# Start-up work of the Swin block kernel redistributed between the Vector, Scalar and Pool engines: K masking, ones columns of the value buffer, late weight products, one statistics step

A Trainium2 kernel in raw Bass, reviewed for correctness before it was run.

## The reference

~~~python
import numpy as np
import jax
import jax.numpy as jnp
def _softmax(x, axis=-1):
    return jax.nn.softmax(x, axis=axis)
def _gelu(x):
    return jax.nn.gelu(x, approximate=True)
def _silu(x):
    return jax.nn.silu(x)
def _sigmoid(x):
    return jax.nn.sigmoid(x)
def _layernorm(x, axis=-1, eps=1e-05):
    m = jnp.mean(x, axis=axis, keepdims=True)
    v = jnp.var(x, axis=axis, keepdims=True)
    return (x - m) / jnp.sqrt(v + eps)
def _scatter_add(tgt, idx, src, axis=0):
    return tgt.at[idx].add(src)
def _segment_sum(src, seg, n):
    return jax.ops.segment_sum(src, seg, n)
kernel_name = 'mk_conv_seq_d1_conv_nchw256_r4_8aa79f'
def setup_inputs(seed: int=0):
    np.random.seed(seed)
    _w = jnp.asarray
    def _rec_inputs():
        import jax
        import jax.numpy as jnp
        _gk = jax.random.key(seed)
        x = -0.0003929 + 0.9999 * jax.random.normal(jax.random.fold_in(_gk, 1), (16, 64, 16, 16), jnp.float32)
        return x
    x = _rec_inputs()
    def _L0_conv_setup():
        import jax, jax.numpy as jnp
        import numpy as np
        C = 64
        HEADS = 8
        WIN = 8
        SHIFT = 4
        HIDDEN = int(C * 4.0)
        EPS = 1e-06
        def _ln2d(x, g, b):
            mu = jnp.mean(x, axis=1, keepdims=True)
            var = jnp.mean(jnp.square(x - mu), axis=1, keepdims=True)
            xh = (x - mu) * jax.lax.rsqrt(var + EPS)
            return xh * g[None, :, None, None] + b[None, :, None, None]
        def _window_partition(x, win):
            b, c, h, w = x.shape
            x = x.reshape(b, c, h // win, win, w // win, win)
            x = jnp.transpose(x, (0, 2, 4, 3, 5, 1))
            return x.reshape(-1, win * win, c)
        def _window_reverse(windows, win, h, w, b):
            c = windows.shape[-1]
            x = windows.reshape(b, h // win, w // win, win, win, c)
            x = jnp.transpose(x, (0, 5, 1, 3, 2, 4))
            return x.reshape(b, c, h, w)
        def _mha(x, in_w, in_b, out_w, out_b):
            nw, L, c = x.shape
            dh = c // HEADS
            qkv = x @ in_w.T + in_b
            q, k, v = jnp.split(qkv, 3, axis=-1)
            reshape_h = lambda t: t.reshape(nw, L, HEADS, dh).transpose(0, 2, 1, 3)
            q, k, v = (reshape_h(q), reshape_h(k), reshape_h(v))
            scores = jnp.einsum('nhid,nhjd->nhij', q, k) / jnp.sqrt(jnp.float32(dh)).astype(x.dtype)
            attn = jax.nn.softmax(scores, axis=-1)
            out = jnp.einsum('nhij,nhjd->nhid', attn, v)
            out = out.transpose(0, 2, 1, 3).reshape(nw, L, c)
            return out @ out_w.T + out_b
        key = jax.random.key(seed)
        ks = jax.random.split(key, 16)
        s = lambda fan: 1.0 / np.sqrt(fan)
        return {'x': jax.random.normal(ks[0], (16, C, 16, 16), jnp.float32), 'norm1_g': jnp.ones((C,), jnp.float32), 'norm1_b': jnp.zeros((C,), jnp.float32), 'in_w': jax.random.normal(ks[1], (3 * C, C), jnp.float32) * s(C), 'in_b': jnp.zeros((3 * C,), jnp.float32), 'out_w': jax.random.normal(ks[2], (C, C), jnp.float32) * s(C), 'out_b': jnp.zeros((C,), jnp.float32), 'proj_w': jax.random.normal(ks[3], (C, C), jnp.float32) * s(C), 'proj_b': jnp.zeros((C,), jnp.float32), 'norm2_g': jnp.ones((C,), jnp.float32), 'norm2_b': jnp.zeros((C,), jnp.float32), 'fc1_w': jax.random.normal(ks[4], (HIDDEN, C), jnp.float32) * s(C), 'fc1_b': jnp.zeros((HIDDEN,), jnp.float32), 'fc2_w': jax.random.normal(ks[5], (C, HIDDEN), jnp.float32) * s(HIDDEN), 'fc2_b': jnp.zeros((C,), jnp.float32)}
    _L0_conv_all = _L0_conv_setup()
    _L0_conv_in = {k: v for k, v in _L0_conv_all.items() if k in ('norm1_g', 'norm1_b', 'in_w', 'in_b', 'out_w', 'out_b', 'proj_w', 'proj_b', 'norm2_g', 'norm2_b', 'fc1_w', 'fc1_b', 'fc2_w', 'fc2_b')}
    del _L0_conv_all
    return {'x': x, 'L0_conv_norm1_g': _L0_conv_in['norm1_g'], 'L0_conv_norm1_b': _L0_conv_in['norm1_b'], 'L0_conv_in_w': _L0_conv_in['in_w'], 'L0_conv_in_b': _L0_conv_in['in_b'], 'L0_conv_out_w': _L0_conv_in['out_w'], 'L0_conv_out_b': _L0_conv_in['out_b'], 'L0_conv_proj_w': _L0_conv_in['proj_w'], 'L0_conv_proj_b': _L0_conv_in['proj_b'], 'L0_conv_norm2_g': _L0_conv_in['norm2_g'], 'L0_conv_norm2_b': _L0_conv_in['norm2_b'], 'L0_conv_fc1_w': _L0_conv_in['fc1_w'], 'L0_conv_fc1_b': _L0_conv_in['fc1_b'], 'L0_conv_fc2_w': _L0_conv_in['fc2_w'], 'L0_conv_fc2_b': _L0_conv_in['fc2_b']}
def reference(x, L0_conv_norm1_g, L0_conv_norm1_b, L0_conv_in_w, L0_conv_in_b, L0_conv_out_w, L0_conv_out_b, L0_conv_proj_w, L0_conv_proj_b, L0_conv_norm2_g, L0_conv_norm2_b, L0_conv_fc1_w, L0_conv_fc1_b, L0_conv_fc2_w, L0_conv_fc2_b):
    import jax
    import jax.numpy as jnp
    def _L0_conv_ref(x, norm1_g, norm1_b, in_w, in_b, out_w, out_b, proj_w, proj_b, norm2_g, norm2_b, fc1_w, fc1_b, fc2_w, fc2_b):
        import jax, jax.numpy as jnp
        import numpy as np
        C = 64
        HEADS = 8
        WIN = 8
        SHIFT = 4
        HIDDEN = int(C * 4.0)
        EPS = 1e-06
        def _ln2d(x, g, b):
            mu = jnp.mean(x, axis=1, keepdims=True)
            var = jnp.mean(jnp.square(x - mu), axis=1, keepdims=True)
            xh = (x - mu) * jax.lax.rsqrt(var + EPS)
            return xh * g[None, :, None, None] + b[None, :, None, None]
        def _window_partition(x, win):
            b, c, h, w = x.shape
            x = x.reshape(b, c, h // win, win, w // win, win)
            x = jnp.transpose(x, (0, 2, 4, 3, 5, 1))
            return x.reshape(-1, win * win, c)
        def _window_reverse(windows, win, h, w, b):
            c = windows.shape[-1]
            x = windows.reshape(b, h // win, w // win, win, win, c)
            x = jnp.transpose(x, (0, 5, 1, 3, 2, 4))
            return x.reshape(b, c, h, w)
        def _mha(x, in_w, in_b, out_w, out_b):
            nw, L, c = x.shape
            dh = c // HEADS
            qkv = x @ in_w.T + in_b
            q, k, v = jnp.split(qkv, 3, axis=-1)
            reshape_h = lambda t: t.reshape(nw, L, HEADS, dh).transpose(0, 2, 1, 3)
            q, k, v = (reshape_h(q), reshape_h(k), reshape_h(v))
            scores = jnp.einsum('nhid,nhjd->nhij', q, k) / jnp.sqrt(jnp.float32(dh)).astype(x.dtype)
            attn = jax.nn.softmax(scores, axis=-1)
            out = jnp.einsum('nhij,nhjd->nhid', attn, v)
            out = out.transpose(0, 2, 1, 3).reshape(nw, L, c)
            return out @ out_w.T + out_b
        shortcut = x
        xn = _ln2d(x, norm1_g, norm1_b)
        b, c, h, w = xn.shape
        win = min(WIN, h, w)
        pad_h = (win - h % win) % win
        pad_w = (win - w % win) % win
        if pad_h or pad_w:
            xn = jnp.pad(xn, ((0, 0), (0, 0), (0, pad_h), (0, pad_w)))
        hp, wp = (xn.shape[2], xn.shape[3])
        shifted = 0 < SHIFT < win
        if shifted:
            xn = jnp.roll(xn, shift=(-SHIFT, -SHIFT), axis=(2, 3))
        windows = _window_partition(xn, win)
        attn_out = _mha(windows, in_w, in_b, out_w, out_b)
        attn_out = attn_out @ proj_w.T + proj_b
        y = _window_reverse(attn_out, win, hp, wp, b)
        if shifted:
            y = jnp.roll(y, shift=(SHIFT, SHIFT), axis=(2, 3))
        if pad_h or pad_w:
            y = y[:, :, :h, :w]
        y = shortcut + y
        z = _ln2d(y, norm2_g, norm2_b)
        z = jnp.einsum('bchw,oc->bohw', z, fc1_w) + fc1_b[None, :, None, None]
        z = jax.nn.gelu(z, approximate=False)
        z = jnp.einsum('bchw,oc->bohw', z, fc2_w) + fc2_b[None, :, None, None]
        return y + z
    def _gn(v, G=32, eps=1e-05):
        B_, C_, H_, W_ = v.shape
        g = v.reshape(B_, G, C_ // G, H_, W_)
        m = jnp.mean(g, axis=(2, 3, 4), keepdims=True)
        s = jnp.var(g, axis=(2, 3, 4), keepdims=True)
        return ((g - m) / jnp.sqrt(s + eps)).reshape(v.shape)
    def _ln_c(v, eps=1e-06):
        m = jnp.mean(v, axis=1, keepdims=True)
        s = jnp.var(v, axis=1, keepdims=True)
        return (v - m) / jnp.sqrt(s + eps)
    def _ln_t(v, eps=1e-05):
        m = jnp.mean(v, axis=-1, keepdims=True)
        s = jnp.var(v, axis=-1, keepdims=True)
        return (v - m) / jnp.sqrt(s + eps)
    def _to_tokens(v):
        B_, C_, H_, W_ = v.shape
        return v.reshape(B_, C_, H_ * W_).transpose(0, 2, 1)
    def _from_tokens(t, like):
        B_, C_, H_, W_ = like.shape
        return t.transpose(0, 2, 1).reshape(B_, C_, H_, W_)
    x = _L0_conv_ref(x, L0_conv_norm1_g, L0_conv_norm1_b, L0_conv_in_w, L0_conv_in_b, L0_conv_out_w, L0_conv_out_b, L0_conv_proj_w, L0_conv_proj_b, L0_conv_norm2_g, L0_conv_norm2_b, L0_conv_fc1_w, L0_conv_fc1_b, L0_conv_fc2_w, L0_conv_fc2_b)
    return x
_drawn_inputs = setup_inputs
def setup_inputs(seed=0):
    import zlib
    import numpy as np
    out = dict(_drawn_inputs(seed))
    spreads = {'L0_conv_norm1_g': (1.0, 0.2),
     'L0_conv_norm1_b': (0.0, 0.1),
     'L0_conv_in_b': (0.0, 0.1),
     'L0_conv_out_b': (0.0, 0.1),
     'L0_conv_proj_b': (0.0, 0.1),
     'L0_conv_norm2_g': (1.0, 0.2),
     'L0_conv_norm2_b': (0.0, 0.1),
     'L0_conv_fc1_b': (0.0, 0.1),
     'L0_conv_fc2_b': (0.0, 0.1)}
    factors = {}
    for name, (base, spread) in spreads.items():
        noise = np.random.default_rng([zlib.crc32(name.encode()), seed]).standard_normal(out[name].shape)
        drawn = base * np.exp(spread * noise) if base else spread * noise
        out[name] = jnp.asarray(drawn.astype(out[name].dtype))
    for name, factor in factors.items():
        out[name] = (out[name] * factor).astype(out[name].dtype)
    return out
~~~

## The kernel before

This version passed the check below.

Parts that the change does not touch are left out, as marked.

~~~python
from contextlib import ExitStack
import numpy as np
import concourse.bass as bass
from concourse import mybir
F32 = mybir.dt.float32
BF16 = mybir.dt.bfloat16
ALU = mybir.AluOpType
ACT = mybir.ActivationFunctionType
AX = mybir.AxisListType
B, C, HH, WW = 16, 64, 16, 16
WIN, SHIFT = 8, 4
HEADS = 8
D = C // HEADS
HIDDEN = 4 * C
EPS = 1e-6
P = 128
TOK = HH * WW
TILES = B // 2
L = WIN * WIN
BLK = TOK // P
GRP = BLK * 2
SLOTS = 4
RG = SLOTS * D
M2 = HIDDEN // P
STEP = 2 * TOK
STEPS = TILES // 2
ALL = TILES * TOK
QB = 4
VB = 5
AHEAD = 3
NV = 10
B1, BQK, QS, BV, OUTB, PROJB, B2, FC2B, FC1B = 0, 1, 2, 3, 4, 5, 6, 7, 8
E_VEC = 0
E_SEL = E_VEC + NV
E_SPREAD = E_SEL + 6
E_ONES = E_SPREAD + 24
E_SLOT = E_ONES + 32
E_ROW = E_SLOT + SLOTS
E_G1 = E_ROW + 2
E_IN = E_G1 + 2
EARLY = E_IN + 3 * C
LATE = HIDDEN + M2 * C + 2 * P + C
def swin_block_kernel(nc, x_tok_d, x_ch_d, early_d, ident_d, late_d, out_d):
    ctx = ExitStack()
    with ctx:
        def sb(name, shape, dtype=F32):
            return ctx.enter_context(nc.sbuf_tensor(name, shape, dtype))
        def bank(name, n=1):
            return ctx.enter_context(nc.psum_tensor(name, [P, n, 512], F32))
        def sem(name):
            return ctx.enter_context(nc.semaphore(name))
# ... lines 52 to 191 left out
        XTOK = [(0, 1), (1, 2), (2, 4), (4, 8)]
# ... lines 193 to 198 left out
        def tokens(k):
            return slice(k * TOK, (k + 1) * TOK)
        def qb(k):
            return (k + 1) % QB
        PAIRED = (3, 5)
# ... lines 204 to 207 left out
        SPLIT = (1, 2, 3, 4, 5)
# ... lines 209 to 220 left out
        def _(sp):
            def mask_heads(k, dst, src, done, heads=SLOTS, tiles=1):
                b, last = qb(k), k + tiles - 1
                sp.wait_ge(qk_copied, last + 1)
                if k < QB:
                    sp.wait_ge(masked_zeroed[k], 1)
                if last >= QB:
                    sp.wait_ge(scores_shifted, 2 * (last - QB) + 2)
                for h in range(heads):
                    sp.dma_start(masked[dst + h:dst + C:SLOTS, b:b + tiles, h],
                                 qk[src + h:src + C:SLOTS, b:b + tiles]).then_inc(done, 16)
            for i, (a, b) in enumerate(XTOK[:2]):
                sp.dma_start(x_tok[:, a * TOK:b * TOK], x_tok_d[:, a * TOK:b * TOK]).then_inc(xtok_loaded[i], 16)
# ... lines 234 to 247 left out
        def _(pe):
# ... lines 249 to 251 left out
            def x_transpose(k):
                if k == 0:
                    pe.wait_ge(x_first_scaled, 1)
                    pe.wait_ge(ident_loaded, 16)
                else:
                    pe.wait_ge(x_scaled, k)
                if k >= 1:
# ... lines 259 to 276 left out
            def project_v(k):
                if k == 0:
                    pe.wait_ge(qk_copied, 1)
                for n in range(BLK):
                    for w in range(2):
# ... lines 282 to 291 left out
            def score_unit(ps, base, stationary, k, w, n, g, u):
                b = qb(k)
                r = base + RG * g
                t = slice((2 * n + u) * L, (2 * n + u + 1) * L)
                o = L * (u if base else u ^ g)
                return nc.tensor.matmul(ps[o:o + L, g, n * TOK:(n + 1) * TOK], qk[r:r + RG, b, w, t],
                                        masked[r:r + RG, b, :, w, t], start=(n == 0), stop=True,
                                        skip_group_check=True, tile_position=(r, o))
            def scores_ready(k, w):
                if k == 0:
                    pe.wait_ge(k_masked_dve, w + 1)
                    pe.wait_ge(k_masked_act, w + 1)
                elif w == 0:
                    pe.wait_ge(k_masked[k % QB], 64 * (k // QB) + (0, 32, 32, 64)[k % QB])
                if k in (1, 2) and w == 0:
                    pe.wait_ge(k_masked_dve, 2 + k)
                if k >= 1:
                    pe.wait_ge(max_found, 2 * k + w)
            def scores_t_ready(k, w):
                if w == 0:
                    j = k - 1 if k - 1 in PAIRED else k
                    pe.wait_ge(q_masked[j % QB], {0: 32, 5: 128, 7: 128}.get(j, 64))
                if k == 0:
                    pe.wait_ge(q_masked_act, w + 1)
                if k + w == 0:
                    pe.wait_ge(max_found, 2)
                if k + w >= 1 and scores_t_bank(k, w) is ps_t:
                    pe.wait_ge(probs_done, 2 * k + w - (k > TILES - 3))
                if scores_t_bank(k, w) is ps_m:
                    if k == TILES - 3:
                        pe.wait_ge(v_copied, 2 * TILES)
                    else:
                        pe.wait_ge(probs_done, 2 * k)
            def scores(k, w):
                scores_ready(k, w)
                for n in range(BLK):
                    for g in range(2):
                        for u in range(2):
                            ins = score_unit(score_bank(k, w), 0, qk, k, w, n, g, u)
                ins.then_inc(scores_done, 1)
            def scores_both(k, w, j, v):
                scores_ready(k, w)
                scores_t_ready(j, v)
                for n in range(BLK):
                    for g in range(2):
                        for u in range(2):
                            ins = score_unit(ps_s, 0, qk, k, w, n, g, u)
                    if n == BLK - 1:
                        ins.then_inc(scores_done, 1)
                    for g in range(2):
                        for u in range(2):
                            score_unit(scores_t_bank(j, v), C, qk, j, v, n, g, u)
            def scores_t(j, w):
                scores_t_ready(j, w)
                for n in range(BLK):
                    for g in range(2):
                        for u in range(2):
                            score_unit(scores_t_bank(j, w), C, qk, j, w, n, g, u)
            def shift_scores(k, w):
                pe.wait_ge(max_spread, 2 * k + w + 1)
                if k + w == 0:
                    pe.wait_ge(minus_sel_made, 1)
                for e in range(2 if k == 0 else 1):
                    for g in range(2):
                        for u in range(2):
                            r = L * (u ^ g)
                            t = scores_t_bank(k, w)[L * u:L * u + L, g, :]
                            if k == 0:
                                ins = nc.tensor.matmul(t.rearrange("q (c e i) -> q c e i", c=8, e=2)[:, :, e, :],
                                                       minus_sel[r:r + L, 2 * e + g, :],
                                                       max_x[r:r + L, 0, w, 0:TOK].rearrange("q (c i) -> q c i", c=8),
                                                       start=False, stop=True, skip_group_check=True, tile_position=(r, L * u))
                            else:
                                ins = nc.tensor.matmul(t, minus_sel[r:r + L, 4 + g, :], max_x[r:r + L, k % 2, w, :],
                                                       start=False, stop=True, skip_group_check=True, tile_position=(r, L * u))
                ins.then_inc(scores_shifted, 1)
            def weigh_values(k, w):
                pe.wait_ge(probs_done, 2 * k + w + 1)
                if w == 0:
                    pe.wait_ge(v_copied, 2 * k + 2)
                    if k >= 1:
                        pe.wait_ge(sums_transposed, k)
                    if k in (0, VB - 1):
                        pe.wait_ge(vz_set, 4 if k else 2)
                u5 = ps_u[:, 0, :].rearrange("q (w n e g i) -> q w n e g i", w=2, n=BLK, e=2, g=2)
                for g in range(2):
                    for n in range(BLK):
                        for h in range(SLOTS):
                            c = ((g * BLK + n) * SLOTS + h) * L
                            ins = nc.tensor.matmul(u5[32 * h:32 * h + 32, w, n, :, g, :],
                                                   vz[:, k % VB, w, n, SLOTS * g + h, :], probs[:, w, c:c + L],
                                                   start=True, stop=True, tile_position=(0, 32 * h))
                ins.then_inc(values_weighed, 1)
            def project_out(k):
                pe.wait_ge(attn_done, k + 1)
                if k == 0:
                    pe.wait_ge(late_weights_made, 6)
                    pe.wait_ge(w_fc1_made, 1)
                if k >= 1:
# ... lines 391 to 393 left out
                for j in range(4):
                    u, c = j // 2, 32 * (j % 2)
                    ins = nc.tensor.matmul(ps_o[32 * j:32 * j + 32, 0, 0:TOK], w_out[:, u, c:c + 32], attn[:],
                                           start=True, stop=True, tile_position=(0, 32 * j))
                ins.then_inc(out_projected, 1)
            def y_sum(k):
                pe.wait_ge(y_done, k + 1)
                pe.wait_ge(y_squared, k + 1)
                for j in range(4):
                    c = k * TOK + L * j
                    ins = nc.tensor.matmul(ps_o[32 * j:32 * j + 32, 0, 0:2 * L], ones2, y_both[:, :, c:c + L],
                                           start=True, stop=True, tile_position=(0, 32 * j))
                ins.then_inc(y_summed, 1)
            def y_spread(k):
# ... lines 408 to 410 left out
                elif k == TILES - 3:
                    pe.wait_ge(sums_transposed, TILES)
                else:
                    pe.wait_ge(y_var_done, TILES)
                cols = 32 if k < TILES - 2 else C
                for b in range(BLK):
                    for c in range(0, P, cols):
# ... lines 418 to 459 left out
            def late_products_bias():
# ... lines 461 to 463 left out
                nc.tensor.matmul(ps_o[:, 0, C + 3:C + 4], w_v_x, vec[0:C, B1:B1 + 1],
                                 start=True, stop=True).then_inc(late_products_done, 1)
            def fc1_mean():
                pe.wait_ge(w_fc1_scaled, 1)
                pe.wait_ge(late_weights_made, 5)
                nc.tensor.matmul(ps_o[:, 0, TOK:2 * TOK], mean_w[:], w_fc1_s[:],
                                 start=True, stop=True).then_inc(w_fc1_mean_done, 1)
            def bias_of_v():
                pe.wait_ge(late_weights_made, 5)
                for w in range(2):
                    ins = nc.tensor.matmul(ps_o[C * w:C * w + C, 0, C + 4:C + 5], w_out[:, 0, :], b_v[:],
                                           start=True, stop=True)
                ins.then_inc(late_products_done, 1)
            def first_slot():
                scores_t(0, 0)
# ... lines 479 to 566 left out
        def _(dve):
            def groups(ap):
                return ap.rearrange("q (n c) -> q n c", n=GRP)
            def ln1_stats(k):
                b = k % 2
                dve.wait_ge(xtok_loaded[xtok_load(k)], 16)
# ... lines 573 to 581 left out
            def ln1_var_first():
                dve.wait_ge(x_moments_done, 1)
                nc.vector.tensor_scalar(var1[:, 0, :], mv1[:, 0, :, 1], EPS, None, op0=ALU.add).then_inc(x_first_var_done, 1)
            def ln1_scale_first():
                dve.wait_ge(x_rstd_done, 1)
                nc.vector.tensor_tensor(groups(xhat[:, 0, :]), groups(x_tok[:, tokens(0)]),
                                        rstd1[:, 0, :].unsqueeze(2).to_broadcast([P, GRP, C]),
                                        op=ALU.mult).then_inc(x_first_scaled, 1)
            def find_max(k, w):
                dve.wait_ge(scores_done, 2 * k + w + 1)
# ... lines 592 to 613 left out
            def scale_attn(k):
# ... lines 615 to 617 left out
                nc.vector.tensor_tensor(attn_tok[:].rearrange("q n (u d) -> q n u d", u=2),
                                        sums[:, :, 0:2 * D].rearrange("q n (u d) -> q n u d", u=2),
                                        recip[:].unsqueeze(3).to_broadcast([P, 16, 2, D]),
                                        op=ALU.mult).then_inc(attn_scaled, 1)
            def transpose_attn(k):
                dve.wait_ge(attn_scaled, k + 1)
# ... lines 624 to 626 left out
            def residual(k):
                dve.wait_ge(out_projected, k + 1)
                if k == 0:
                    dve.wait_ge(xch_loaded, 16)
                    dve.wait_ge(late_weights_made, 6)
                nc.vector.scalar_tensor_tensor(y_all[:, tokens(k)], ps_o[:, 0, 0:TOK], b_out[:, 0:1], x_ch[:, tokens(k)],
                                               op0=ALU.add, op1=ALU.add).then_inc(y_done, 1)
            def ln2_var(k):
                if k >= TILES - 2:
                    dve.wait_ge(y_summed, k + 1)
                    dve.wait_ge(y_var_row_done, k)
                    nc.vector.tensor_copy(y_mean[:], ps_o[:, 0, 0:L]).then_inc(y_mean_done, 1)
                    dve.wait_ge(y_mean_done, k - TILES + 3)
                    nc.vector.tensor_tensor(y_msq[:], y_mean[:], y_mean[:], op=ALU.mult).then_inc(y_msq_done, 1)
                dve.wait_ge(y_msq_done, k + 1)
                if k >= 1:
                    dve.wait_ge(y_var_done, k)
                nc.vector.scalar_tensor_tensor(y_var_row[:], ps_o[:, 0, L:2 * L], EPS, y_msq[:],
                                               op0=ALU.add, op1=ALU.subtract).then_inc(y_var_row_done, 1)
                dve.wait_ge(y_var_row_done, k + 1)
# ... lines 647 to 649 left out
            def ln2_scale(k):
                dve.wait_ge(y_rstd_spread, k + 2 if k == TILES - 2 else k + 1)
                if k < TILES - 3:
                    dve.wait_ge(y_msq_done, k + 2)
                nc.vector.tensor_tensor(z_all[:, tokens(k)], y_all[:, tokens(k)], spread_bank(k),
                                        op=ALU.mult).then_inc(z_done, 1)
            def mask_k_first(w):
                if w == 0:
                    dve.wait_ge(qk_first_copied, 1)
                else:
                    dve.wait_ge(qk_copied, 1)
                for h in range(3):
                    ins = nc.vector.tensor_scalar(masked[0:C, qb(0), h, w], qk[C:P, qb(0), w], slot_mask[C:P, h:h + 1], None,
                                                  op0=ALU.mult)
                ins.then_inc(k_masked_dve, 1)
            def late_weights():
                dve.wait_ge(late_products_done, 1)
                for u in range(2):
                    nc.vector.tensor_scalar(w_out[:, u, :], ps_o[:, 0, 0:C], row_mask[:, u:u + 1], None,
                                            op0=ALU.mult).then_inc(late_weights_made, 1)
                nc.vector.tensor_tensor(b_fc1[:], ps_o[:, 0, C + 1:C + 1 + M2], vec[:, FC1B:FC1B + M2],
                                        op=ALU.add).then_inc(late_weights_made, 1)
                nc.vector.tensor_tensor(b_out[:], ps_o[:, 0, C:C + 1], vec[:, PROJB:PROJB + 1],
                                        op=ALU.add).then_inc(late_weights_made, 1)
                nc.vector.tensor_tensor(b_v[:], ps_o[:, 0, C + 3:C + 4], vec[:, BV:BV + 1],
                                        op=ALU.add).then_inc(late_weights_made, 1)
            def late_bias():
                dve.wait_ge(late_weights_made, 5)
                dve.wait_ge(late_products_done, 2)
                nc.vector.tensor_tensor(b_out[:], b_out[:], ps_o[:, 0, C + 4:C + 5], op=ALU.add).then_inc(late_weights_made, 1)
                dve.wait_ge(w_fc1_mean_done, 1)
                dve.wait_ge(w_fc1_scaled, 1)
                nc.vector.tensor_tensor(w_fc1[:], w_fc1_s[:], ps_o[:, 0, TOK:2 * TOK],
                                        op=ALU.subtract).then_inc(w_fc1_made, 1)
            def set_ones(first, last):
                v = vz[:, first:last].rearrange("q b w n h e -> q (b w n h) e")
                for u in range(2):
                    nc.vector.memset(v[L * u:L * u + L, :, 2 * D + u:2 * D + u + 1], 1.0).then_inc(vz_set, 1)
            def spread_max_first(w):
                dve.wait_ge(max_transposed, w + 1)
                nc.vector.tensor_tensor(max_x[:, 0, w, 0:TOK].rearrange("q (c i) -> q c i", c=8),
                                        bf16_high(max_t[:, w, :]).unsqueeze(1).to_broadcast([P, 8, 32]),
                                        spread8.unsqueeze(2).to_broadcast([P, 8, 32]),
                                        op=ALU.mult).then_inc(max_spread, 1)
            def mask_k_half(k):
                dve.wait_ge(qk_copied, k + 1)
                dve.wait_ge(masked_zeroed[k], 1)
                for h in (2, 3):
                    ins = nc.vector.tensor_scalar(masked[0:C, qb(k), h], qk[C:P, qb(k)], slot_mask[C:P, h:h + 1], None,
                                                  op0=ALU.mult)
                ins.then_inc(k_masked_dve, 1)
            def finish(s):
                dve.wait_ge(y_done, 2 * s + 2)
                if s >= 2:
                    dve.wait_ge(stored[s - 2], 16)
                for i, (a, b) in enumerate(store_parts(s)):
                    dve.wait_ge(fc2_done, s + 1 + i)
                    nc.vector.scalar_tensor_tensor(result[:, s % 2, a:b], fc2_bank(s, a)[:, 0, a:b], vec[:, FC2B:FC2B + 1],
                                                   y_all[:, s * STEP + a:s * STEP + b],
                                                   op0=ALU.add, op1=ALU.add).then_inc(result_done, 1)
            def slot(t):
                if t > AHEAD:
                    ln2_scale(t - AHEAD - 1)
                if tile_ok(t - AHEAD):
                    ln2_var(t - AHEAD)
                if tile_ok(t + 1):
                    find_max(t + 1, 0)
                if t == 0:
                    mask_k_half(2)
                if t >= 1 and tile_ok(t + AHEAD + 2):
                    ln1_stats(t + AHEAD + 2)
                if tile_ok(t - 1):
                    transpose_sums(t - 1)
                if tile_ok(t + 1):
                    split_max(t + 1, 0)
                if tile_ok(t - 2) and t - 2 not in SPLIT:
                    residual(t - 2)
                if tile_ok(t + 1):
                    transpose_max(t + 1, 0)
                if tile_ok(t - 1):
                    invert_sums(t - 1)
                if tile_ok(t + 1):
                    find_max(t + 1, 1)
                if tile_ok(t - 1):
                    scale_attn(t - 1)
                if tile_ok(t + 1):
                    split_max(t + 1, 1)
                if t == 0:
                    late_weights()
                if tile_ok(t + 1):
                    transpose_max(t + 1, 1)
                if t == 0:
                    dve.wait_ge(vz_zeroed, 2)
                    set_ones(VB - 1, VB)
                if tile_ok(t - 1):
                    transpose_attn(t - 1)
                if t == 1:
                    late_bias()
            nc.vector.memset(zeros[:], 0.0).then_inc(zeros_set, 1)
            nc.vector.memset(mean_w[:], 1.0 / P).then_inc(mean_w_set, 1)
            nc.vector.memset(masked[:, qb(0)].rearrange("q h w t -> q (h w t)"), 0.0).then_inc(masked_zeroed[0], 1)
            nc.vector.memset(vz[:, 1].rearrange("q w n h e -> q (w n h e)"), 0.0).then_inc(vz_zeroed_dve, 1)
            ln1_stats(0)
            ln1_var_first()
            dve.wait_ge(early_loaded, 16)
            nc.vector.tensor_scalar(w_scaled[:, 0:C], w_in_t[:, 0:C], g1, float(D) ** -0.5,
                                    op0=ALU.mult, op1=ALU.mult)
            nc.vector.tensor_scalar(w_scaled[:, C:3 * C], w_in_t[:, C:3 * C], g1, None,
                                    op0=ALU.mult).then_inc(w_in_scaled, 1)
            ln1_stats(1)
            ln1_scale_first()
            dve.wait_ge(w_in_mean_done, 1)
            dve.wait_ge(w_in_scaled, 1)
            nc.vector.tensor_tensor(w_qkv[:], w_scaled[:], ps_u[:, 0, 0:3 * C], op=ALU.subtract).then_inc(w_qkv_made, 1)
            dve.wait_ge(bias_product_done, 1)
            nc.vector.tensor_scalar(b_qk[:], ps_o[:, 0, 0:1], vec[:, BQK:BQK + 1], vec[:, QS:QS + 1],
                                    op0=ALU.add, op1=ALU.mult).then_inc(b_qk_made, 1)
            ln1_stats(2)
            ln1_stats(3)
            mask_k_first(0)
            mask_k_first(1)
            find_max(0, 0)
            find_max(0, 1)
            split_max(0, 0)
            transpose_max(0, 0)
            spread_max_first(0)
            mask_k_half(1)
            split_max(0, 1)
            transpose_max(0, 1)
            spread_max_first(1)
            ln1_stats(4)
            dve.wait_ge(vz_zeroed, 1)
            dve.wait_ge(vz_zeroed_dve, 1)
            dve.wait_ge(vz_zeroed_act, 2)
            set_ones(0, VB - 1)
            ln1_stats(5)
            for t in range(TILES):
                slot(t)
            ln2_scale(TILES - 4)
            ln2_var(TILES - 3)
            transpose_sums(TILES - 1)
            invert_sums(TILES - 1)
            residual(TILES - 2)
            scale_attn(TILES - 1)
            transpose_attn(TILES - 1)
            ln2_scale(TILES - 3)
            ln2_var(TILES - 2)
            residual(TILES - 1)
# ... lines 798 to 805 left out
        def _(act):
            def copy_xn(k):
# ... lines 808 to 810 left out
                nc.scalar.activation(xn[:, k % 2, :].rearrange("q (n u i) -> q u n i", n=BLK, u=2),
                                     ps_m[:, :, 0:P].rearrange("q u (n i) -> q u n i", n=BLK),
                                     ACT.Copy).then_inc(xn_copied, 1)
            def copy_qk(k):
                act.wait_ge(v_projected, k + 1)
                if k >= QB:
                    act.wait_ge(scores_shifted, 2 * (k - QB) + 2)
                nc.scalar.activation(qk[:, qb(k)], ps_m[:, :, 0:TOK], ACT.Identity,
                                     bias=b_qk[:, 0:1]).then_inc(qk_copied, 1)
            def copy_qk_first():
                act.wait_ge(qk_projected, 1)
                act.wait_ge(b_qk_made, 1)
                for w in range(2):
                    nc.scalar.activation(qk[:, qb(0), w], ps_m[:, w, 0:TOK], ACT.Identity,
                                         bias=b_qk[:, 0:1]).then_inc(qk_copied if w else qk_first_copied, 1)
            def copy_v(k):
                act.wait_ge(v_projected, k + 1)
                if k in (0, VB - 1):
                    act.wait_ge(vz_zeroed, 2 if k else 1)
                elif k == 1:
                    act.wait_ge(vz_zeroed_dve, 1)
                elif k < VB:
                    act.wait_ge(vz_zeroed_act, k - 1)
                if k >= VB:
                    act.wait_ge(values_weighed, 2 * (k - VB) + 2)
                for u in range(2):
                    r = slice(L * u, L * u + L)
                    nc.scalar.activation(
                        vz[r, k % VB, :, :, :, D * u:D * u + D].rearrange("q w n h d -> q w (n h) d"),
                        ps_m[r, :, TOK:TOK + P].rearrange("q w (m d) -> q w m d", d=D),
                        ACT.Copy).then_inc(v_copied, 1)
            def exponentiate(k, w):
                act.wait_ge(scores_shifted, 2 * k + w + 1)
# ... lines 844 to 846 left out
            def bias_y(k):
                act.wait_ge(out_projected, k + 1)
                if k > SPLIT[0]:
                    act.wait_ge(y_done, k)
                nc.scalar.activation(y_part[:], ps_o[:, 0, 0:TOK], ACT.Identity, bias=b_out[:, 0:1]).then_inc(y_part_done, 1)
            def square_y(k):
                act.wait_ge(y_done, k + 1)
                nc.scalar.activation(y_sq[:, tokens(k)], y_all[:, tokens(k)], ACT.Square).then_inc(y_squared, 1)
            def mask_k_first():
                act.wait_ge(qk_copied, 1)
                act.wait_ge(masked_zeroed[0], 1)
                for w in range(2):
                    nc.scalar.activation(masked[0:C, qb(0), 3, w], qk[C:P, qb(0), w], ACT.Copy,
                                         scale=slot_mask[C:P, 3:4]).then_inc(k_masked_act, 1)
            def mask_q_first(w):
                for h in (2, 3):
                    ins = nc.scalar.activation(masked[C:P, qb(0), h, w], qk[0:C, qb(0), w], ACT.Copy, scale=slot_mask[0:C, h:h + 1])
                ins.then_inc(q_masked_act, 1)
            def square_mean(k):
                act.wait_ge(y_summed, k + 1)
                if k >= 1:
                    act.wait_ge(y_var_row_done, k)
                nc.scalar.activation(y_msq[:], ps_o[:, 0, 0:L], ACT.Square).then_inc(y_msq_done, 1)
            def gelu(s, m):
                act.wait_ge(fc1_done, 2 * s + m + 1)
                if s == 0 and m == 0:
                    act.wait_ge(late_weights_made, 3)
                if s >= 2:
                    act.wait_ge(fc2_done, s - 1)
# ... lines 876 to 898 left out
            act.wait_ge(early_loaded, 16)
            nc.scalar.activation(minus_sel[:], sel6.unsqueeze(2).to_broadcast([P, 6, L]), ACT.Copy).then_inc(minus_sel_made, 1)
            act.wait_ge(zeros_set, 1)
            for b in (2, 3):
                nc.scalar.activation(vz[:, b].rearrange("q w n h e -> q (w n h e)"), zeros[:, 0:1].to_broadcast([P, 1024]),
                                     ACT.Copy).then_inc(vz_zeroed_act, 1)
            copy_xn(0)
            copy_qk_first()
# ... lines 907 to 909 left out
            copy_xn(1)
            mask_q_first(1)
            copy_qk(1)
            copy_v(1)
            act.wait_ge(late_loaded, 16)
            nc.scalar.activation(w_fc1_s[:], w_fc1_t, ACT.Copy, scale=g2).then_inc(w_fc1_scaled, 1)
            copy_xn(2)
            exponentiate(0, 0)
            copy_qk(2)
            copy_v(2)
            exponentiate(0, 1)
            copy_xn(3)
            copy_qk(3)
            copy_v(3)
            copy_xn(4)
            for t in range(1, TILES):
                slot(t)
            gelu(0, 0)
            square_y(TILES - 2)
            gelu(0, 1)
            gelu(1, 0)
            square_y(TILES - 1)
            gelu(1, 1)
            for s in range(2, STEPS):
                for m in range(M2):
                    gelu(s, m)
        @block.gpsimd
        def _(pool):
            def groups(ap):
                return ap.rearrange("q (n c) -> q n c", n=GRP)
            def ln1_rstd(k):
                b = k % 2
                if k == 0:
                    pool.wait_ge(x_first_var_done, 1)
                else:
                    pool.wait_ge(x_moments_done, k + 1)
                    nc.gpsimd.tensor_scalar(var1[:, b, :], mv1[:, b, :, 1], 1.0, EPS,
                                            op0=ALU.mult, op1=ALU.add).then_inc(x_var_done, 1)
                    pool.wait_ge(x_var_done, k)
                nc.gpsimd.tensor_tensor(rstd1[:, b, :], var1[:, b, :], minus_half[:], op=ALU.pow).then_inc(x_rstd_done, 1)
            def ln1_scale(k):
                b = k % 2
                pool.wait_ge(x_rstd_done, k + 1)
                if k >= 2:
                    pool.wait_ge(x_transposed, k - 1)
                nc.gpsimd.tensor_tensor(groups(xhat[:, b, :]), groups(x_tok[:, tokens(k)]),
                                        rstd1[:, b, :].unsqueeze(2).to_broadcast([P, GRP, C]),
                                        op=ALU.mult).then_inc(x_scaled, 1)
            def spread_max(k, w):
                pool.wait_ge(max_transposed, 2 * k + w + 1)
                if k >= 2:
                    pool.wait_ge(scores_shifted, 2 * (k - 2) + w + 1)
                nc.gpsimd.tensor_tensor(max_x[:, k % 2, w, :].rearrange("q (n i) -> q n i", n=16),
                                        bf16_high(max_t[:, w, :]).unsqueeze(1).to_broadcast([P, 16, 32]),
                                        spread16.unsqueeze(2).to_broadcast([P, 16, 32]),
                                        op=ALU.mult).then_inc(max_spread, 1)
            def ln2_rstd(k):
                pool.wait_ge(y_var_done, k + 1)
                if k >= 2:
                    pool.wait_ge(y_rstd_spread, k - 1)
                nc.gpsimd.tensor_tensor(rstd2[:, k % 2], y_var[:, :, 0:2],
                                        minus_half[:].rearrange("q (n w) -> q n w", n=BLK), op=ALU.pow).then_inc(y_rstd_done, 1)
            def residual(k):
                pool.wait_ge(y_part_done, k - SPLIT[0] + 1)
                nc.gpsimd.tensor_tensor(y_all[:, tokens(k)], y_part[:], x_ch[:, tokens(k)], op=ALU.add).then_inc(y_done, 1)
            def zero_values(b):
                nc.gpsimd.memset(vz[:, b].rearrange("q w n h e -> q (w n h e)"), 0.0).then_inc(vz_zeroed, 1)
            def slot(t):
                if t >= 1:
                    spread_max(t, 1)
                if tile_ok(t - AHEAD):
                    ln2_rstd(t - AHEAD)
                if t - 2 in SPLIT:
                    residual(t - 2)
                if tile_ok(t + 1):
                    spread_max(t + 1, 0)
                if tile_ok(t + AHEAD + 2):
                    ln1_rstd(t + AHEAD + 2)
                    ln1_scale(t + AHEAD + 2)
            def zero_masked(k):
                nc.gpsimd.memset(masked[:, qb(k)].rearrange("q h w t -> q (h w t)"), 0.0).then_inc(masked_zeroed[k], 1)
            nc.gpsimd.memset(minus_half[:], -0.5).then_inc(half_set, 1)
            zero_masked(1)
            zero_masked(2)
            zero_values(0)
            pool.wait_ge(half_set, 1)
            ln1_rstd(0)
            ln1_rstd(1)
            ln1_scale(1)
            pool.wait_ge(early_loaded, 16)
            ln1_rstd(2)
            ln1_scale(2)
            pool.wait_ge(max_found, 1)
            zero_masked(3)
            ln1_rstd(3)
            ln1_scale(3)
            zero_values(VB - 1)
            ln1_rstd(4)
            ln1_scale(4)
            for t in range(TILES):
                slot(t)
            for k in range(TILES - 3, TILES):
                ln2_rstd(k)
def kernel(**inputs):
    import concourse.bacc as bacc
    from concourse.bass_utils import run_bass_kernel_spmd
    a = {k.replace("L0_conv_", ""): np.asarray(v) for k, v in inputs.items()}
    f = a["x"].dtype
    xr = np.roll(a["x"], (-SHIFT, -SHIFT), (2, 3)).reshape(2, TILES, C, HH // WIN, WIN, WW // WIN, WIN)
    x_ch = xr.transpose(5, 2, 1, 0, 3, 4, 6).reshape(P, ALL)
# ... lines 1020 to 1023 left out
    qk_ch = (q % C // 32 * SLOTS + q % SLOTS) * D + q % 32 // SLOTS
    slot_mask = np.zeros((P, SLOTS), f)
    slot_mask[q, q % SLOTS] = 1
    in_w = np.concatenate([a["in_w"][qk_ch[:C]], a["in_w"][C + qk_ch[:C]], a["in_w"][2 * C:]], 0)
    sel6 = np.zeros((P, 6), f)
# ... lines 1029 to 1035 left out
    ones2[q, q // C] = 1.0 / C
    row_mask = np.zeros((P, 2), f)
    row_mask[q, q // D % 2] = 1
    def twice(v):
        return np.concatenate([v, v], 0)
    in_b = a["in_b"]
    q_scale = np.where(q < C, float(D) ** -0.5, 1.0).astype(f)
    vecs = np.stack([twice(a["norm1_b"]), np.concatenate([in_b[:C][qk_ch[:C]], in_b[C:2 * C][qk_ch[:C]]]), q_scale, in_b[2 * C:][row_ch],
                     twice(a["out_b"]), twice(a["proj_b"]), twice(a["norm2_b"]),
                     twice(a["fc2_b"]), a["fc1_b"][:P], a["fc1_b"][P:]], 1)
    early = np.concatenate([vecs, sel6, spread8, spread16.reshape(P, 16), ones2, slot_mask, row_mask,
                            twice(a["norm1_g"])[:, None], twice(a["norm2_g"])[:, None], twice(in_w.T)], 1)
    late = np.concatenate([twice(a["fc1_w"].T),
                           a["fc2_w"].T.reshape(M2, P, C).transpose(1, 0, 2).reshape(P, M2 * C),
# ... lines 1050 to 1053 left out
    for name, v in (("x_tok_d", x_tok), ("x_ch_d", x_ch), ("early_d", early), ("ident_d", ident), ("late_d", late)):
        arrays[name] = np.ascontiguousarray(v)
        args.append(nc.dram_tensor(name, v.shape, mybir.dt.from_np(v.dtype), kind="ExternalInput").ap())
    args.append(nc.dram_tensor("out_d", (P, ALL), F32, kind="ExternalOutput").ap())
# ... lines 1058 to 1063 left out
~~~

## The change

The change takes start-up work off the Vector engine. The half-mask of K for tile 2 and the two masked copies of the fused output weight move to the Scalar engine. The ones columns of all five value slots are set in one pass on Pool. The three late bias sums move into Vector slot 1, and `ln1_stats(5)` moves into slot 0. The PE waits are adjusted to the new producers.

~~~diff
--- before.py
+++ after.py
@@ -302,10 +302,12 @@
                     pe.wait_ge(k_masked_dve, w + 1)
                     pe.wait_ge(k_masked_act, w + 1)
                 elif w == 0:
                     pe.wait_ge(k_masked[k % QB], 64 * (k // QB) + (0, 32, 32, 64)[k % QB])
-                if k in (1, 2) and w == 0:
-                    pe.wait_ge(k_masked_dve, 2 + k)
+                if k == 1 and w == 0:
+                    pe.wait_ge(k_masked_dve, 3)
+                if k == 2 and w == 0:
+                    pe.wait_ge(k_masked_act, 3)
                 if k >= 1:
                     pe.wait_ge(max_found, 2 * k + w)
             def scores_t_ready(k, w):
                 if w == 0:
@@ -370,10 +372,10 @@
                 if w == 0:
                     pe.wait_ge(v_copied, 2 * k + 2)
                     if k >= 1:
                         pe.wait_ge(sums_transposed, k)
-                    if k in (0, VB - 1):
-                        pe.wait_ge(vz_set, 4 if k else 2)
+                    if k == 0:
+                        pe.wait_ge(vz_set, 2)
                 u5 = ps_u[:, 0, :].rearrange("q (w n e g i) -> q w n e g i", w=2, n=BLK, e=2, g=2)
                 for g in range(2):
                     for n in range(BLK):
                         for h in range(SLOTS):
@@ -661,13 +663,10 @@
                 for h in range(3):
                     ins = nc.vector.tensor_scalar(masked[0:C, qb(0), h, w], qk[C:P, qb(0), w], slot_mask[C:P, h:h + 1], None,
                                                   op0=ALU.mult)
                 ins.then_inc(k_masked_dve, 1)
-            def late_weights():
-                dve.wait_ge(late_products_done, 1)
-                for u in range(2):
-                    nc.vector.tensor_scalar(w_out[:, u, :], ps_o[:, 0, 0:C], row_mask[:, u:u + 1], None,
-                                            op0=ALU.mult).then_inc(late_weights_made, 1)
+            def late_biases():
+                dve.wait_ge(late_weights_made, 2)
                 nc.vector.tensor_tensor(b_fc1[:], ps_o[:, 0, C + 1:C + 1 + M2], vec[:, FC1B:FC1B + M2],
                                         op=ALU.add).then_inc(late_weights_made, 1)
                 nc.vector.tensor_tensor(b_out[:], ps_o[:, 0, C:C + 1], vec[:, PROJB:PROJB + 1],
                                         op=ALU.add).then_inc(late_weights_made, 1)
@@ -680,23 +679,19 @@
                 dve.wait_ge(w_fc1_mean_done, 1)
                 dve.wait_ge(w_fc1_scaled, 1)
                 nc.vector.tensor_tensor(w_fc1[:], w_fc1_s[:], ps_o[:, 0, TOK:2 * TOK],
                                         op=ALU.subtract).then_inc(w_fc1_made, 1)
-            def set_ones(first, last):
-                v = vz[:, first:last].rearrange("q b w n h e -> q (b w n h) e")
-                for u in range(2):
-                    nc.vector.memset(v[L * u:L * u + L, :, 2 * D + u:2 * D + u + 1], 1.0).then_inc(vz_set, 1)
             def spread_max_first(w):
                 dve.wait_ge(max_transposed, w + 1)
                 nc.vector.tensor_tensor(max_x[:, 0, w, 0:TOK].rearrange("q (c i) -> q c i", c=8),
                                         bf16_high(max_t[:, w, :]).unsqueeze(1).to_broadcast([P, 8, 32]),
                                         spread8.unsqueeze(2).to_broadcast([P, 8, 32]),
                                         op=ALU.mult).then_inc(max_spread, 1)
-            def mask_k_half(k):
-                dve.wait_ge(qk_copied, k + 1)
-                dve.wait_ge(masked_zeroed[k], 1)
+            def mask_k_half():
+                dve.wait_ge(qk_copied, 2)
+                dve.wait_ge(masked_zeroed[1], 1)
                 for h in (2, 3):
-                    ins = nc.vector.tensor_scalar(masked[0:C, qb(k), h], qk[C:P, qb(k)], slot_mask[C:P, h:h + 1], None,
+                    ins = nc.vector.tensor_scalar(masked[0:C, qb(1), h], qk[C:P, qb(1)], slot_mask[C:P, h:h + 1], None,
                                                   op0=ALU.mult)
                 ins.then_inc(k_masked_dve, 1)
             def finish(s):
                 dve.wait_ge(y_done, 2 * s + 2)
@@ -713,10 +708,10 @@
                 if tile_ok(t - AHEAD):
                     ln2_var(t - AHEAD)
                 if tile_ok(t + 1):
                     find_max(t + 1, 0)
-                if t == 0:
-                    mask_k_half(2)
+                if t == 1:
+                    late_biases()
                 if t >= 1 and tile_ok(t + AHEAD + 2):
                     ln1_stats(t + AHEAD + 2)
                 if tile_ok(t - 1):
                     transpose_sums(t - 1)
@@ -725,23 +720,20 @@
                 if tile_ok(t - 2) and t - 2 not in SPLIT:
                     residual(t - 2)
                 if tile_ok(t + 1):
                     transpose_max(t + 1, 0)
+                if t == 0:
+                    ln1_stats(5)
                 if tile_ok(t - 1):
                     invert_sums(t - 1)
                 if tile_ok(t + 1):
                     find_max(t + 1, 1)
                 if tile_ok(t - 1):
                     scale_attn(t - 1)
                 if tile_ok(t + 1):
                     split_max(t + 1, 1)
-                if t == 0:
-                    late_weights()
                 if tile_ok(t + 1):
                     transpose_max(t + 1, 1)
-                if t == 0:
-                    dve.wait_ge(vz_zeroed, 2)
-                    set_ones(VB - 1, VB)
                 if tile_ok(t - 1):
                     transpose_attn(t - 1)
                 if t == 1:
                     late_bias()
@@ -772,18 +764,13 @@
             find_max(0, 1)
             split_max(0, 0)
             transpose_max(0, 0)
             spread_max_first(0)
-            mask_k_half(1)
+            mask_k_half()
             split_max(0, 1)
             transpose_max(0, 1)
             spread_max_first(1)
             ln1_stats(4)
-            dve.wait_ge(vz_zeroed, 1)
-            dve.wait_ge(vz_zeroed_dve, 1)
-            dve.wait_ge(vz_zeroed_act, 2)
-            set_ones(0, VB - 1)
-            ln1_stats(5)
             for t in range(TILES):
                 slot(t)
             ln2_scale(TILES - 4)
             ln2_var(TILES - 3)
@@ -857,8 +844,19 @@
                 act.wait_ge(masked_zeroed[0], 1)
                 for w in range(2):
                     nc.scalar.activation(masked[0:C, qb(0), 3, w], qk[C:P, qb(0), w], ACT.Copy,
                                          scale=slot_mask[C:P, 3:4]).then_inc(k_masked_act, 1)
+            def mask_k_half():
+                act.wait_ge(qk_copied, 3)
+                act.wait_ge(masked_zeroed[2], 1)
+                for h in (2, 3):
+                    ins = nc.scalar.activation(masked[0:C, qb(2), h], qk[C:P, qb(2)], ACT.Copy, scale=slot_mask[C:P, h:h + 1])
+                ins.then_inc(k_masked_act, 1)
+            def late_weights():
+                act.wait_ge(late_products_done, 1)
+                for u in range(2):
+                    nc.scalar.activation(w_out[:, u, :], ps_o[:, 0, 0:C], ACT.Copy,
+                                         scale=row_mask[:, u:u + 1]).then_inc(late_weights_made, 1)
             def mask_q_first(w):
                 for h in (2, 3):
                     ins = nc.scalar.activation(masked[C:P, qb(0), h, w], qk[0:C, qb(0), w], ACT.Copy, scale=slot_mask[0:C, h:h + 1])
                 ins.then_inc(q_masked_act, 1)
@@ -918,10 +916,12 @@
             copy_qk(2)
             copy_v(2)
             exponentiate(0, 1)
             copy_xn(3)
+            mask_k_half()
             copy_qk(3)
             copy_v(3)
+            late_weights()
             copy_xn(4)
             for t in range(1, TILES):
                 slot(t)
             gelu(0, 0)
@@ -971,8 +971,15 @@
                                         minus_half[:].rearrange("q (n w) -> q n w", n=BLK), op=ALU.pow).then_inc(y_rstd_done, 1)
             def residual(k):
                 pool.wait_ge(y_part_done, k - SPLIT[0] + 1)
                 nc.gpsimd.tensor_tensor(y_all[:, tokens(k)], y_part[:], x_ch[:, tokens(k)], op=ALU.add).then_inc(y_done, 1)
+            def set_ones():
+                pool.wait_ge(vz_zeroed, 2)
+                pool.wait_ge(vz_zeroed_dve, 1)
+                pool.wait_ge(vz_zeroed_act, 2)
+                v = vz[:].rearrange("q b w n h e -> q (b w n h) e")
+                for u in range(2):
+                    nc.gpsimd.memset(v[L * u:L * u + L, :, 2 * D + u:2 * D + u + 1], 1.0).then_inc(vz_set, 1)
             def zero_values(b):
                 nc.gpsimd.memset(vz[:, b].rearrange("q w n h e -> q (w n h e)"), 0.0).then_inc(vz_zeroed, 1)
             def slot(t):
                 if t >= 1:
@@ -1003,8 +1010,9 @@
             zero_masked(3)
             ln1_rstd(3)
             ln1_scale(3)
             zero_values(VB - 1)
+            set_ones()
             ln1_rstd(4)
             ln1_scale(4)
             for t in range(TILES):
                 slot(t)
~~~

## The check

The check is the build for the chip, then a run in the instruction-level simulator with its race detector on. The run must end, and the outputs must be finite and agree with the reference within bounds. The ways it can end:

A. it passes
B. a data race: two accesses to the same memory (SBUF, PSUM or DRAM) that nothing orders, a PSUM bank conflict among them
C. a semaphore race: a wait that different increments can meet, or an increment or clear that is not ordered with a wait and can change what the wait sees
D. deadlock or hang: instructions wait on each other for ever, whether the build finds the cycle, the simulator stops, or the run times out
E. NaN or inf turns up in an output or on the way
F. wrong values: finite, but they differ from the reference by more than the check allows
G. a read of memory that was never written or still holds another tile's data, or an access out of bounds
H. the build refuses the kernel: no space, an operand or instruction that the hardware rules do not allow, or a check of the builder such as low-precision accumulation
I. the chip stops the program with an error

## The review, before the run

**Late weights and biases (highest risk).** `late_weights_made` used to be raised by Vector alone. Now Scalar raises it twice. Vector's `late_biases` waits `dve.wait_ge(late_weights_made, 2)` and then adds three.
- Values 1 and 2 can only come from Scalar, 3 is still `b_fc1`, 5 is `b_v`, and 6 comes from `late_bias`. The waits for 3 (`gelu`), 5 (`fc1_mean`, `bias_of_v`) and 6 (`project_out`, `residual`) keep their meaning.
- In bank `ps_o`, Scalar reads columns 0:C after `late_products_done` reaches 1. Vector reads columns C to C+3 only after Scalar's two reads have finished. The next visible PE writes, `fc1_mean` and `bias_of_v`, wait for 5. PE, Scalar and Vector therefore never meet in that bank, as far as the visible code shows.
- Values do not change: `ACT.Copy` with a 0/1 per-partition scale equals the old multiply. `w_fc1_s` already uses `Copy` with a pointer scale.

**Deadlock around that move.** `late_biases` now follows `find_max(2, 0)`, which needs `scores(2, 0)` from PE.
- If the unseen PE schedule issued `fc1_mean` or `bias_of_v` before `scores(2, 0)`, the wait for 5 would never end.
- Of Vector's counts, `scores(2, 0)` waits only for `max_found` 4, from `find_max(1, 1)`. In the old Vector order that came before `late_weights`, so the natural PE order puts these scores first. `late_bias` at the end of slot 1 also fits a later placement.
- Scalar's `late_weights` sits before `copy_xn(4)`. It would hang only if PE issued the late products after work that needs `xn_copied` 5 or `probs_done` 3. The old consumer stood in Vector slot 0, before `transpose_max(1, 1)`, which makes that unlikely.
- Neither point can be closed from the shown lines. This is the place that deserves the least trust.

**K mask for tile 2.** `k_masked_act` goes 1, 2 in `mask_k_first`, then 3 in `mask_k_half`, all on one engine. PE waits for 3 at k=2. `k_masked_dve` ends at 3, and nothing waits for 4 any more.
- The writer waits `qk_copied` 3 (its own `copy_qk(2)`) and `masked_zeroed[2]`. The DMA count of 32 for this tile still stands for heads 0 and 1, so heads 2 and 3 do not overlap it.
- Slot `qb(2)` is reused at tile 6, behind `scores_shifted` 6. That follows the tile-2 scores and hence this mask.
- Input and scale both start at partition 64 and the output at 0, the form `mask_k_first` already uses.

**Ones columns.** Pool's `set_ones` waits `vz_zeroed` 2, `vz_zeroed_dve` 1 and `vz_zeroed_act` 2, which covers slots 0 and 4, slot 1, and slots 2 and 3. All five slots are zeroed first, including by Pool itself, with a real semaphore wait.
- The view has 5·2·2·8 = 160 groups of 32 elements. Columns 16 and 17 are written on partition halves 0:64 and 64:128.
- `copy_v` writes columns 0 to 15, so unordered `copy_v` calls touch other bytes. The earlier version had the same overlap in time for slots 1 to 3.
- `vz_set` totals 2 and PE waits for 2 at k=0, before any read. Dropping the wait at k=4 is safe because the one pass covers slot 4.
- The three waits depend only on start-up work, so Pool cannot be caught in a cycle there.

**`ln1_stats(5)`.** It now follows `transpose_max(1, 0)`. Its consumer, Pool's `ln1_rstd(5)`, already came after `spread_max(1, 0)`, which needs that same transpose. No new cycle arises. The order 4, 5, 6 and the parity of `mv1` are kept, and the step still precedes `find_max(1, 1)`.

**Removed Vector waits.** `qk_copied` 3 and the `vz` zeroing waits guarded only the moved operations among the visible ones. `late_products_done` 1 is inherited through `late_weights_made`.

**Build rules.** Pool touches SBUF only. Scalar reads fp32 PSUM and writes SBUF. No tensor is added, so space does not change.

Chances: A 75%, B 5%, C 3%, D 12%, E 1%, F 2%, G 1%, H 1%, I 0%.

Forecast: A.

## The result

The version failed with a data race.

~~~text
RaceCondition: Serialization hazard (Pool instruction with Q7 core 0 writing SBUF partitions 64-79 then Pool instruction with Q7 core 4 writing SBUF partitions 64-79): the earlier instruction is Pool instruction #23 and engine Pool is only synchronized with Pool instructions through #21 when the current instruction issues; two Q7 cores both reading, or both writing, the same 16 SBUF partitions at the same time can corrupt data and hang the Pool engine (seen on trn2 hardware). Make the Pool engine wait for the earlier instruction's completion before it issues the current one.
Earlier instruction:
I-1982 :  PL Memset out=[dt.float32@vz_set+327697:[[5120, 64], [32, 160]]] mode=Const constant=1065353216  update:S[vz_set]++1
Current instruction:
I-1984 :  PL TensorScalarPtr wait:S[x_moments_done]>=5 out=[dt.float32@var1_set:[[8, 128], [1, 4]]] in=[dt.float32@mv1_set+1:[[16, 128], [2, 4]], 1, 0.000001] op0=AluOpType.mult reverse0=False op1=AluOpType.add reverse1=False apply_transpose=False is_tensor_scalar_addr=False is_scalar_tensor_tensor=False is_tensor_tensor_scan=False negate_second_output=False  update:S[x_var_done]++1
~~~

## The repair

A later version passed the same check. Against the failing version:

~~~diff
--- before.py
+++ after.py
@@ -973,18 +973,19 @@
                 pool.wait_ge(y_part_done, k - SPLIT[0] + 1)
                 nc.gpsimd.tensor_tensor(y_all[:, tokens(k)], y_part[:], x_ch[:, tokens(k)], op=ALU.add).then_inc(y_done, 1)
             def set_ones():
                 pool.wait_ge(vz_zeroed, 2)
                 pool.wait_ge(vz_zeroed_dve, 1)
                 pool.wait_ge(vz_zeroed_act, 2)
                 v = vz[:].rearrange("q b w n h e -> q (b w n h) e")
                 for u in range(2):
                     nc.gpsimd.memset(v[L * u:L * u + L, :, 2 * D + u:2 * D + u + 1], 1.0).then_inc(vz_set, 1)
+                    pool.wait_ge(vz_set, u + 1)
             def zero_values(b):
                 nc.gpsimd.memset(vz[:, b].rearrange("q w n h e -> q (w n h e)"), 0.0).then_inc(vz_zeroed, 1)
             def slot(t):
                 if t >= 1:
                     spread_max(t, 1)
                 if tile_ok(t - AHEAD):
                     ln2_rstd(t - AHEAD)
                 if t - 2 in SPLIT:
                     residual(t - 2)
~~~

## Why

**The lines.** The fault lies in the new Pool function `set_ones` and in what follows it:

- `nc.gpsimd.memset(v[L * u:L * u + L, :, 2 * D + u:2 * D + u + 1], 1.0).then_inc(vz_set, 1)` for u = 0 and 1;
- then `ln1_rstd(4)`, with no wait on `vz_set` between them.

**The earlier instruction.** One partition of `vz` holds 5·2·2·8·32 = 5120 elements. The printed offset 327697 is 64·5120 + 17, and 17 is 2·D + 1. The pattern has 64 partitions and 160 groups of 32. The constant 1065353216 is the bit pattern of 1.0. So it is the u = 1 memset, on partitions 64 to 127.

**The current instruction.** It waits `x_moments_done` >= 5, which is k + 1 for k = 4, and writes all 128 partitions of `var1`. It is the `tensor_scalar` at the head of `ln1_rstd(4)`.

**How they clash.** By the message, Q7 core 0 writes partitions 64-79 in the memset, while core 4 writes them in the `var1` instruction. The checker therefore counts cores from an instruction's start partition. The memset uses cores 0 to 3 for partitions 64 to 127, and the full-width instruction uses cores 4 to 7 there.

Each core goes on when its own share is done. Core 4 has no share of the memset and may start on `var1` while core 0 is still writing `vz`.

The only wait between the memset and the `var1` instruction is `pool.wait_ge(x_moments_done, k + 1)`. The message says Pool is synchronized only through #21 there, and the memset is #23.

No byte is shared: one instruction writes `vz`, the other `var1`. The hazard is two cores writing the same 16 partitions at once.

**Why it was new.** Every other operand in the Pool block is written over the whole partition dimension, so each core always meets the same partitions, in program order. The old `set_ones` ran on Vector. The moved one is the first Pool instruction to start at partition 64. The u = 0 memset starts at 0 and keeps the usual assignment, and the message does not name it.

**The repair.** Its one added line is `pool.wait_ge(vz_set, u + 1)`, run after each memset. Only these two memsets raise `vz_set`. The value 2 therefore means that both have completed, and Pool issues `ln1_rstd(4)` only after that. This is a real completion wait on the earlier instruction, so it cures the fault.

For the reported pair only the u = 1 wait is needed. The u = 0 wait separates the two memsets, which by the same assignment touch different partitions. The message does not name that pair. No run of a version with only the u = 1 wait is shown.

The moved K mask, late weights, late biases and `ln1_stats(5)` are unchanged in the version that passed, and have nothing to do with the failure.

**Not settled.** The shown Pool code has 18 compute instructions up to the u = 1 memset, so the tool's #23 counts something more. The evidence does not say what.

## On a chip

The fault can show there, by the tool's message: two Q7 cores writing the same 16 partitions at once can corrupt data and hang the Pool engine, "seen on trn2 hardware". The Trainium skill, page "GPSIMD Engine Reference", supports one part of the mechanism: consecutive Pool instructions are no barrier between cores. The split of cores by start partition rests on the tool's message. Its own stated harm is a stale read, and no chip run of this kernel is shown.

## The review in hindsight

The review forecast A and gave B 5%. The step that went wrong is the ones-columns paragraph. It noted that columns "are written on partition halves 0:64 and 64:128", and also "All five slots are zeroed first, including by Pool itself, with a real semaphore wait" and "Pool cannot be caught in a cycle there". These statements hold; the fault is in what the paragraph left out.

It checked what comes before the memsets and which bytes `copy_v` shares with them. It never asked which Pool instruction comes next. It did not consider that two Pool instructions with no byte in common may still need a wait between them.

The code shows `set_ones()` followed by `ln1_rstd(4)`. Its first instruction waits only on `x_moments_done`, and no Pool line waits on `vz_set`. It also shows that this is the only Pool operand starting at partition 64. The GPSIMD page says that the cores are not held together between instructions. Its wording that core k serves partitions 16k to 16k+15 of every instruction, taken literally, puts the same cores on the same partitions in both instructions, so the exact core numbers were hard to foresee. The change of partition range was not.

The largest doubt, 12% on a deadlock around the late weights, is answered by the repaired version, which passes with those lines unchanged.

## What to carry to other kernels

When an instruction moves to Pool, compare its start partition with those of its Pool neighbours. By this checker a start at partition 64 hands those partitions to other Q7 cores than a full-width instruction does. Check that a Pool wait that proves that instruction complete, or an explicit drain, comes before the next Pool instruction in which another Q7 core writes the same 16 partitions that it writes, or reads the same ones that it reads, even when the two use different tensors. Check likewise that the moved instruction waits for the Pool instructions before it on those partitions, as `set_ones` does with `vz_zeroed`. Waits in front of the moved instruction, or on a count that does not depend on its completion, do not order what follows it.
